# Cross-attention: the first batch's first stacked-key placement moved from the sync queue to the gpsimd queue, with its own semaphore

A Trainium2 kernel in raw Bass, reviewed for correctness before it was run.

## The reference

~~~python
import numpy as np
import jax
import jax.numpy as jnp
def _softmax(x, axis=-1):
    return jax.nn.softmax(x, axis=axis)
def _gelu(x):
    return jax.nn.gelu(x, approximate=True)
def _silu(x):
    return jax.nn.silu(x)
def _sigmoid(x):
    return jax.nn.sigmoid(x)
def _layernorm(x, axis=-1, eps=1e-05):
    m = jnp.mean(x, axis=axis, keepdims=True)
    v = jnp.var(x, axis=axis, keepdims=True)
    return (x - m) / jnp.sqrt(v + eps)
def _scatter_add(tgt, idx, src, axis=0):
    return tgt.at[idx].add(src)
def _segment_sum(src, seg, n):
    return jax.ops.segment_sum(src, seg, n)
kernel_name = 'mk_decoder_preln_d1_seqx_r2_e878f8'
def setup_inputs(seed: int=0):
    np.random.seed(seed)
    _w = jnp.asarray
    def _rec_inputs():
        import jax
        import jax.numpy as jnp
        _rk = jax.random.key(seed)
        x = -0.0003929 + 0.9999 * jax.random.normal(jax.random.fold_in(_rk, 1), (16, 224, 512), jnp.float32)
        _lenS = 224 - jax.random.randint(jax.random.fold_in(_rk, 7), (16,), 0, max(1, 224 // 4) + 1, jnp.int32)
        _lenS2 = 750 - jax.random.randint(jax.random.fold_in(_rk, 8), (16,), 0, max(1, 750 // 4) + 1, jnp.int32)
        _ctx_768P = jax.random.normal(jax.random.fold_in(_rk, 11), (16, 16, 384), jnp.float32)
        _ctx_768c = jax.random.dirichlet(jax.random.fold_in(_rk, 511), 0.3 * jnp.ones((16,), jnp.float32), (16, 750))
        _ctx_768t = jnp.einsum('bsk,bkd->bsd', _ctx_768c, _ctx_768P)
        _ctx_768t = _ctx_768t * jax.lax.rsqrt(jnp.mean(jnp.square(_ctx_768t)) + 1e-12) * 0.953939
        ctx_768 = 0.00095986 + 0.999812 * (_ctx_768t + 0.3 * jax.random.normal(jax.random.fold_in(_rk, 611), (16, 750, 384), jnp.float32))
        _validS = jnp.arange(224)[None, :] < _lenS[:, None]
        _validS2 = jnp.arange(750)[None, :] < _lenS2[:, None]
        _causal = jnp.tril(jnp.ones((224, 224), dtype=bool))
        mask_BxS2_bf1 = jnp.ones((16, 750), dtype=bool)
        return (x, ctx_768, mask_BxS2_bf1)
    x, ctx_768, mask_BxS2_bf1 = _rec_inputs()
    def _L0_attn_setup():
        import jax, jax.numpy as jnp
        import numpy as np
        B, T, D = (1, 2048, 512)
        H, KD, VD = (16, 64, 64)
        MIN_THETA, MAX_THETA = (1.0, 10000.0)
        def _sin_cos(t, d, dtype):
            half = d // 2
            p = jnp.arange(half, dtype=dtype) / (half - 1)
            thetas = MIN_THETA * (MAX_THETA / MIN_THETA) ** p
            pos = jnp.arange(t, dtype=dtype)[:, None] / thetas[None, :]
            return (jnp.sin(pos), jnp.cos(pos))
        def _rope(x, sin, cos):
            d = x.shape[-1] // 2
            x_hi, x_lo = (x[..., :d], x[..., d:])
            y_lo = x_lo * cos + x_hi * sin
            y_hi = x_hi * cos - x_lo * sin
            return jnp.concatenate([y_lo, y_hi], axis=-1)
        key = jax.random.key(seed)
        k0, k1, k2 = jax.random.split(key, 3)
        x = jax.random.normal(k0, (B, T, D), dtype=jnp.float32)
        W_in = jax.random.normal(k1, ((2 * KD + VD) * H, D), dtype=jnp.float32) * 0.02
        b_in = jnp.zeros(((2 * KD + VD) * H,), dtype=jnp.float32)
        W_out = jax.random.normal(k2, (D, H * VD), dtype=jnp.float32) * 0.02
        b_out = jnp.zeros((D,), dtype=jnp.float32)
        return {'x': x, 'W_in': W_in, 'b_in': b_in, 'W_out': W_out, 'b_out': b_out}
    _L0_attn_all = _L0_attn_setup()
    _L0_attn_in = {k: v for k, v in _L0_attn_all.items() if k in ('W_in', 'b_in', 'W_out', 'b_out')}
    del _L0_attn_all
    def _L0_xattn_setup():
        import jax, jax.numpy as jnp
        import numpy as np
        DIM = 512
        CTX_DIM = 384
        HEADS = 16
        key = jax.random.key(seed)
        ks = jax.random.split(key, 7)
        B, N, M = (4, 2048, 128)
        x = jax.random.normal(ks[0], (B, N, DIM), dtype=jnp.float32)
        context = jax.random.normal(ks[1], (B, M, CTX_DIM), dtype=jnp.float32)
        context_mask = jnp.ones((B, M), dtype=bool)
        s_d = 1.0 / np.sqrt(DIM)
        s_c = 1.0 / np.sqrt(CTX_DIM)
        Wq = jax.random.normal(ks[2], (DIM, DIM), dtype=jnp.float32) * s_d
        Wk = jax.random.normal(ks[3], (CTX_DIM, DIM), dtype=jnp.float32) * s_c
        Wv = jax.random.normal(ks[4], (CTX_DIM, DIM), dtype=jnp.float32) * s_c
        Wo = jax.random.normal(ks[5], (DIM, DIM), dtype=jnp.float32) * s_d
        return {'x': x, 'context': context, 'context_mask': context_mask, 'Wq': Wq, 'Wk': Wk, 'Wv': Wv, 'Wo': Wo}
    _L0_xattn_all = _L0_xattn_setup()
    _L0_xattn_in = {k: v for k, v in _L0_xattn_all.items() if k in ('Wq', 'Wk', 'Wv', 'Wo')}
    del _L0_xattn_all
    def _L0_ffn_setup():
        import jax, jax.numpy as jnp
        import numpy as np
        E = 8
        K = 2
        CF = 1.25
        key = jax.random.key(seed)
        kx, kr, kg, ku, kd = jax.random.split(key, 5)
        D, F = (512, 2048)
        x = jax.random.normal(kx, (4, 1024, D), dtype=jnp.float32)
        router_w = 0.02 * jax.random.normal(kr, (E, D), dtype=jnp.float32)
        wg = jax.random.normal(kg, (E, D, F), dtype=jnp.float32) / np.sqrt(D)
        wu = jax.random.normal(ku, (E, D, F), dtype=jnp.float32) / np.sqrt(D)
        wd = jax.random.normal(kd, (E, F, D), dtype=jnp.float32) / np.sqrt(F)
        return {'x': x, 'router_w': router_w, 'wg': wg, 'wu': wu, 'wd': wd}
    _L0_ffn_all = _L0_ffn_setup()
    _L0_ffn_in = {k: v for k, v in _L0_ffn_all.items() if k in ('router_w', 'wg', 'wu', 'wd')}
    del _L0_ffn_all
    return {'x': x, 'ctx_768': ctx_768, 'mask_BxS2_bf1': mask_BxS2_bf1, 'L0_attn_W_in': _L0_attn_in['W_in'], 'L0_attn_b_in': _L0_attn_in['b_in'], 'L0_attn_W_out': _L0_attn_in['W_out'], 'L0_attn_b_out': _L0_attn_in['b_out'], 'L0_xattn_Wq': _L0_xattn_in['Wq'], 'L0_xattn_Wk': _L0_xattn_in['Wk'], 'L0_xattn_Wv': _L0_xattn_in['Wv'], 'L0_xattn_Wo': _L0_xattn_in['Wo'], 'L0_ffn_router_w': _L0_ffn_in['router_w'], 'L0_ffn_wg': _L0_ffn_in['wg'], 'L0_ffn_wu': _L0_ffn_in['wu'], 'L0_ffn_wd': _L0_ffn_in['wd']}
def reference(x, ctx_768, mask_BxS2_bf1, L0_attn_W_in, L0_attn_b_in, L0_attn_W_out, L0_attn_b_out, L0_xattn_Wq, L0_xattn_Wk, L0_xattn_Wv, L0_xattn_Wo, L0_ffn_router_w, L0_ffn_wg, L0_ffn_wu, L0_ffn_wd):
    import jax
    import jax.numpy as jnp
    def _L0_attn_ref(x, W_in, b_in, W_out, b_out):
        import jax, jax.numpy as jnp
        import numpy as np
        B, T, D = (1, 2048, 512)
        H, KD, VD = (16, 64, 64)
        MIN_THETA, MAX_THETA = (1.0, 10000.0)
        def _sin_cos(t, d, dtype):
            half = d // 2
            p = jnp.arange(half, dtype=dtype) / (half - 1)
            thetas = MIN_THETA * (MAX_THETA / MIN_THETA) ** p
            pos = jnp.arange(t, dtype=dtype)[:, None] / thetas[None, :]
            return (jnp.sin(pos), jnp.cos(pos))
        def _rope(x, sin, cos):
            d = x.shape[-1] // 2
            x_hi, x_lo = (x[..., :d], x[..., d:])
            y_lo = x_lo * cos + x_hi * sin
            y_hi = x_hi * cos - x_lo * sin
            return jnp.concatenate([y_lo, y_hi], axis=-1)
        b, t, _ = x.shape
        proj = x @ W_in.T + b_in
        i1, i2 = (KD * H, 2 * KD * H)
        q = proj[..., :i1].reshape(b, t, H, KD).transpose(0, 2, 1, 3)
        k = proj[..., i1:i2].reshape(b, t, H, KD).transpose(0, 2, 1, 3)
        v = proj[..., i2:].reshape(b, t, H, VD).transpose(0, 2, 1, 3)
        sin, cos = _sin_cos(t, KD, x.dtype)
        q = _rope(q, sin, cos)
        k = _rope(k, sin, cos)
        scale = 1.0 / np.sqrt(KD)
        att = jnp.einsum('bhqd,bhkd->bhqk', q, k) * jnp.asarray(scale, x.dtype)
        mask = jnp.tril(jnp.ones((t, t), dtype=bool))
        att = jnp.where(mask[None, None], att, jnp.asarray(-jnp.inf, x.dtype))
        att = jax.nn.softmax(att, axis=-1)
        y = jnp.einsum('bhqk,bhkd->bhqd', att, v)
        y = y.transpose(0, 2, 1, 3).reshape(b, t, H * VD)
        return y @ W_out.T + b_out
    def _L0_xattn_ref(x, context, context_mask, Wq, Wk, Wv, Wo):
        import jax, jax.numpy as jnp
        import numpy as np
        DIM = 512
        CTX_DIM = 384
        HEADS = 16
        B, N, _ = x.shape
        M = context.shape[1]
        hd = DIM // HEADS
        scale = hd ** (-0.5)
        q = (x @ Wq).reshape(B, N, HEADS, hd).transpose(0, 2, 1, 3)
        k = (context @ Wk).reshape(B, M, HEADS, hd).transpose(0, 2, 1, 3)
        v = (context @ Wv).reshape(B, M, HEADS, hd).transpose(0, 2, 1, 3)
        scores = jnp.einsum('bhid,bhjd->bhij', q, k) * scale
        max_neg = -jnp.finfo(scores.dtype).max
        scores = jnp.where(context_mask[:, None, None, :], scores, max_neg)
        attn = jax.nn.softmax(scores, axis=-1)
        out = jnp.einsum('bhij,bhjd->bhid', attn, v)
        out = out.transpose(0, 2, 1, 3).reshape(B, N, DIM)
        return out @ Wo
    def _L0_ffn_ref(x, router_w, wg, wu, wd):
        import jax, jax.numpy as jnp
        import numpy as np
        E = 8
        K = 2
        CF = 1.25
        B, L, D = x.shape
        xf = x.reshape(-1, D)
        N = xf.shape[0]
        capacity = max(1, int(CF * N / E))
        logits = xf @ router_w.T
        probs = jax.nn.softmax(logits, axis=-1)
        topw, topi = jax.lax.top_k(probs, K)
        topw = topw / (topw.sum(-1, keepdims=True) + 1e-06)
        fe = topi.reshape(-1)
        fw = topw.reshape(-1)
        ft = jnp.repeat(jnp.arange(N), K)
        order = jnp.lexsort((-fw, fe))
        se, sw, st = (fe[order], fw[order], ft[order])
        counts = jax.ops.segment_sum(jnp.ones_like(se), se, num_segments=E)
        starts = jnp.cumsum(counts) - counts
        rank = jnp.arange(N * K) - starts[se]
        keep = rank < capacity
        pos = jnp.where(keep, rank, capacity)
        disp = jnp.zeros((E, capacity + 1, D), x.dtype).at[se, pos].set(xf[st])
        disp = disp[:, :capacity]
        g = jnp.einsum('ecd,edf->ecf', disp, wg)
        u = jnp.einsum('ecd,edf->ecf', disp, wu)
        eo = jnp.einsum('ecf,efd->ecd', jax.nn.silu(g) * u, wd)
        gathered = eo[se, jnp.minimum(pos, capacity - 1)]
        contrib = gathered * (sw * keep.astype(x.dtype))[:, None]
        out = jnp.zeros_like(xf).at[st].add(contrib)
        return out.reshape(B, L, D)
    x = x + _L0_attn_ref(_layernorm(x, axis=-1), L0_attn_W_in, L0_attn_b_in, L0_attn_W_out, L0_attn_b_out)
    x = x + _L0_xattn_ref(_layernorm(x, axis=-1), ctx_768, mask_BxS2_bf1, L0_xattn_Wq, L0_xattn_Wk, L0_xattn_Wv, L0_xattn_Wo)
    x = x + _L0_ffn_ref(_layernorm(x, axis=-1), L0_ffn_router_w, L0_ffn_wg, L0_ffn_wu, L0_ffn_wd)
    return x
_drawn_inputs = setup_inputs
def setup_inputs(seed=0):
    import zlib
    import numpy as np
    out = dict(_drawn_inputs(seed))
    spreads = {'L0_attn_b_in': (0.0, 0.1), 'L0_attn_b_out': (0.0, 0.1)}
    factors = {}
    for name, (base, spread) in spreads.items():
        noise = np.random.default_rng([zlib.crc32(name.encode()), seed]).standard_normal(out[name].shape)
        drawn = base * np.exp(spread * noise) if base else spread * noise
        out[name] = jnp.asarray(drawn.astype(out[name].dtype))
    for name, factor in factors.items():
        out[name] = (out[name] * factor).astype(out[name].dtype)
    return out
~~~

## The kernel before

This version passed the check below.

Parts that the change does not touch are left out, as marked.

~~~python
import concourse.bass as bass
from concourse import mybir
from contextlib import ExitStack
import numpy as np
F32 = mybir.dt.float32
F32R = mybir.dt.float32r
I32 = mybir.dt.int32
U32 = mybir.dt.uint32
ALU = mybir.AluOpType
ACT = mybir.ActivationFunctionType
AX = mybir.AxisListType
B, T, D = 16, 224, 512
N = B * T
P = 128
HT = T // 2
KD = D // P
EPS = 1e-5
SH, SD = 16, 64
SG = SH // 4
SV = SH * SD
NEG = -3.0e38
def mm3(pe, out, lhs, rhs, first, last):
# ... lines 23 to 30 left out
PAIRS = SH // 2
SLN_STEPS = 2 + 2 + 3 + 9 + 2
class Opening:
    def __init__(self, c, nc):
        W = KD * 3 * SV
        base = nc.sbuf_base
        arena = c.enter_context(nc.sbuf_tensor("arena", [P, 2 * W + 4 * D], F32))
        def place(name, at, shape, dt=F32):
            return nc.alloc_sbuf_tensor_at(name, shape, dt, offset=base + 4 * at)
        KQ, KC = KD * D, CD * D
        self.win_hi, self.win_lo = (place(f"win_{n}", i * W, [P, KD, 3 * SV], F32R) for i, n in enumerate(("hi", "lo")))
        self.wq = [place(f"wq{i}", i * KQ, [P, KD, D], F32R) for i in range(2)]
        self.wk = [place(f"wk{i}", 2 * KQ + i * KC, [P, CD, D], F32R) for i in range(2)]
# ... lines 44 to 49 left out
        at += KB * C
        self.xt, self.xres = (place(n, at + i * 2 * D, [HT, 2, D]) for i, n in enumerate(("x_xt", "x_xres")))
        at += 4 * D
        self.raws = [place("x_raw0", at, [P, KD, D]), place("x_raw1", at + KQ, [P, CD, D]), raw_v]
# ... lines 54 to 58 left out
        self.mk8 = place("mk8", at + D, [P, S2], mybir.dt.uint8)
        self.xres1, self.xn1 = (place(n, 2 * W + i * 2 * D, [HT, 2, D]) for i, n in enumerate(("xres", "xn")))
        self.pt[0] = place("x_pt0", 2 * W, [KR, 3, 2 * T])
        self.part = place("part", 2 * W + block, [KR, 2 * T])
        self.rz = place("x_rz", 2 * W + block + 2 * T, [P, T])
        self.ident = c.enter_context(nc.sbuf_tensor("ident", [P, P], F32))
        def sem(name):
            return c.enter_context(nc.semaphore(name))
# ... lines 67 to 71 left out
def self_attention(nc, x, ctx, cmask, w_in, b_in, w_out, b_out, w_q, w_k, w_v, router_w, cst, x1, x1n, obias, op):
    with ExitStack() as outer:
        def sb(stack, name, shape, dt=F32):
            return stack.enter_context(nc.sbuf_tensor(name, shape, dt))
        def sem(name):
            return outer.enter_context(nc.semaphore(name))
# ... lines 78 to 121 left out
        with ExitStack() as c:
            NATS, BANKS_W = 14, 6
# ... lines 124 to 128 left out
            ps = [c.enter_context(nc.psum_tensor(f"w_ps{i}", [P, 512], F32)) for i in range(BANKS_W)]
            psB, psO = (c.enter_context(nc.psum_tensor(n, [P, 512], F32)) for n in ("w_psB", "w_psO"))
# ... lines 131 to 206 left out
        with ExitStack() as c:
# ... lines 208 to 220 left out
            pj = c.enter_context(nc.psum_tensor("pj", [P, 512], F32))
            pv = [c.enter_context(nc.psum_tensor(f"pv{i}", [P, 512], F32)) for i in range(2)]
            psS = [c.enter_context(nc.psum_tensor(f"psS{i}", [P, 512], F32)) for i in range(2)]
            psT = [c.enter_context(nc.psum_tensor(f"psT{i}", [P, 512], F32)) for i in range(2)]
            psY = c.enter_context(nc.psum_tensor("psY", [P, 512], F32))
# ... lines 226 to 233 left out
            SWAPS = [(0, 32), (32, 0), (64, 96), (96, 64)]
# ... lines 235 to 245 left out
            with nc.Block() as block:
                @block.sync
                def _(sp):
# ... lines 249 to 272 left out
                    def open_cross():
                        sp.wait_ge(v_full, 4 * B)
                        for i, w in enumerate((w_q, w_k, w_v)):
                            sp.dma_start(op.raws[i][:], w.rearrange("(k p) n -> p k n", p=P)).then_inc(op.w_loaded[i], 16)
                        sp.dma_start(op.mk8[:], cmask[0:1, :].to_broadcast((P, S2))).then_inc(op.m_loaded, 16)
# ... lines 278 to 631 left out
KB = 6
KR = S2 // KB
CD = C // P
XH, XD = 16, 32
HALF = S2 // 2
KHALF = (slice(0, 374), slice(374, 750))
SHALF = (slice(0, 376), slice(374, 750))
BIG = float(2.0 ** 100)
UNITS = ("K10 V04 M1_0 K11 Q2 V05 Q3 M0_0 X0 X1 "
         "K20 V10 M1_1 K21 V11 V12 V13 N0 M0_1 N1 O0 L "
         "K30 M1_2 O1 K31 V14 V15 C00 C10 Q0 C20 M0_2 C01 Q1 C11 "
         "K00 C21 V00 M1_3 K01 V01 V02 V03 M0_3").split()
U_PRE = "X0 X1 C00 C10 C20 C01 C11 C21 Q0 Q1 K00 K01 V00 V01 V02 V03".split()
U_FIRST = [n for n in UNITS if n not in ("M1_0", "O0", "O1", "N0", "N1", "L")]
U_SECOND = [n for n in UNITS if n not in ("N0", "N1", "L")]
U_LAST = [n for n in UNITS if n[0] not in "XC" and n not in ("Q0", "Q1", "K00", "K01", "V00", "V01", "V02", "V03")]
U_LAST = U_LAST + "M1_4 N0_14 N1_14 L_14 N0_15 N1_15 L_15".split()
BANKS = 3
class Bank:
    def __init__(self, at, b, per_batch):
        self.bank = at % BANKS
        self.n = at + b * per_batch
        self.before = at // BANKS + b * (per_batch // BANKS)
        self.after = self.before + 1
def unit_of(b, name):
    if isinstance(b, int) and b == -1:
# ... lines 658 to 677 left out
E = 8
RLN_STEPS = 2 + 2 + 3
NEWTON_STEPS = 3 * 4 + 2
def cross_attention(nc, x1, x1n, ctx, cmask, w_o, router_w, cst, x2, rows_w, logits, op):
    with ExitStack() as outer:
        def sb(stack, name, shape, dt=F32):
            return stack.enter_context(nc.sbuf_tensor(name, shape, dt))
        def sem(name):
            return outer.enter_context(nc.semaphore(name))
        wq, wk, wv, wo, ident, rw = op.wq, op.wk, op.wv, op.wo, op.ident, op.rw
        rwT = sb(outer, "rwT", [P, KD, E])
        with ExitStack() as c:
# ... lines 690 to 692 left out
            qT = [sb(c, f"qT{i}", [P, KD, T], F32R) for i in range(2)]
            kT = [[sb(c, f"kT{p}{i}", [P, S2], F32R) for i in range(2)] for p in range(2)]
            k_st = [sb(c, f"k_st{i}", [P, S2], F32R) for i in range(8)]
            v = sb(c, "x_v", [KR, KB, D])
            ones = sb(c, "x_ones", [KR, XD])
            valid = sb(c, "valid", [P, 1])
            mk = sb(c, "mk", [P, S2])
            mx = sb(c, "x_mx", [HT, 4, 2])
            less = sb(c, "x_less", [P, 1])
            pt = [op.pt[0], sb(c, "x_pt1", [KR, 3, 2 * T]), op.pt[2], op.pt[3]]
            part, yT, rz = op.part, op.yT, op.rz
            ptsum = [sb(c, f"ptsum{i}", [KR, T]) for i in range(8)]
            xr = sb(c, "x_xr", [HT, 2, D])
            xrT = [sb(c, "x_xrT0", [P, KD, HT]), op.xrT1]
            stats, mv, lnw = sb(c, "x_stats", [HT, 2, 6]), sb(c, "x_mv", [HT, 2, 2]), sb(c, "x_lnw", [HT, 8])
            pj = [c.enter_context(nc.psum_tensor(f"x_pj{i}", [P, 512], F32)) for i in range(BANKS)]
            psS = c.enter_context(nc.psum_tensor("x_psS", [P, 2, 512], F32))
            psE = [c.enter_context(nc.psum_tensor(f"x_psE{i}", [P, 512], F32)) for i in range(2)]
            psYZ = c.enter_context(nc.psum_tensor("x_psYZ", [P, 512], F32))
            psY, psZ = psYZ[:, 0:T], psYZ[:, T:2 * T]
            gate, filled, zeroed, stored, rw_turned, rw_out, wo_loaded = (
                sem("x_" + n) for n in ("gate", "filled", "zeroed", "stored", "rw_turned", "rw_out", "wo_loaded"))
            x_loaded, c_loaded, m_loaded, xres_loaded = op.x_loaded, op.c_loaded, op.m_loaded, op.xres_loaded
            pj_full, hi_done, s_full, s_taken, m_high, valid_done = (
                sem("x_" + n) for n in ("pj_full", "hi_done", "s_full", "s_taken", "m_high", "valid_done"))
            st_full, exp_done, y_full, z_full, recip, y_ready, mask_step, parted, pt_summed = (
                sem("x_" + n) for n in ("st_full", "exp_done", "y_full", "z_full", "recip", "y_ready", "mask_step", "parted", "pt_summed"))
            rln, xr_ready, xr_stored = (sem("x_" + n) for n in ("rln", "xr_ready", "xr_stored"))
            newton = sem("x_newton")
            last_sum, last_out, last_added = (sem("x_" + n) for n in ("last_sum", "last_out", "last_added"))
            last_norm = sem("x_last_norm")
            pj_free = [sem(f"x_pj_free{i}") for i in range(BANKS)]
            k_placed = [sem(f"k_placed{j}") for j in range(4)]
            q_placed = [sem(f"q_placed{j}") for j in range(2)]
            xv = x1.rearrange("(b h p) d -> b p h d", p=HT, h=2)
            nv = x1n.rearrange("(b h p) d -> b p h d", p=HT, h=2)
            ov = x2.rearrange("(b h p) d -> b p h d", p=HT, h=2)
            rv = rows_w.rearrange("(b h p) d -> b p h d", p=HT, h=2)[:, :, :, 0:D]
            cv = ctx.rearrange("b (k p) d -> b p k d", p=KR)
            def at(view, b, pat):
                return view[b] if isinstance(b, int) else view[bass.ds(b, 1)].rearrange(pat)
            def below(n, k):
                return isinstance(n, int) and n < k
            def k_mult(g):
                return 16 * (4 if g < 2 else 3)
            def placed(b, g):
                return 224 * b + (64, 128, 176, 224)[g]
            def all_batches(e, body):
                body(0, True, False)
                body(1, False, False)
                with e.Fori(2, B - 1) as b:
                    body(b, False, False)
                body(B - 1, False, True)
            with nc.Block() as block:
                @block.sync
                def _(sp):
                    def load_x(b, turned=None):
                        if turned is not None:
                            hold(sp, gate, pj_full, turned.n + 1)
                        sp.dma_start(xt[:], at(nv, b, "o p h d -> (o p) h d")).then_inc(x_loaded, 16)
                    def load_ctx(b):
                        if not below(b, 1):
                            hold(sp, gate, mask_step, 3 * b)
                        sp.dma_start(ctxt[:], at(cv, b, "o p k d -> (o p) k d")).then_inc(c_loaded, 16)
                        sp.dma_start(mk8[:], cmask[b:b + 1, :].to_broadcast((P, S2)) if isinstance(b, int)
                                     else cmask[bass.ds(b, 1), :].to_broadcast((P, S2))).then_inc(m_loaded, 16)
                    def load_res(b):
                        if not below(b, 1):
                            hold(sp, gate, stored, 16 * b)
                            hold(sp, gate, xr_ready, 2 * b)
                        sp.dma_start(xres[:], at(xv, b, "o p h d -> (o p) h d")).then_inc(xres_loaded, 16)
                    def store(b, u):
                        hold(sp, gate, pj_free[u.bank], u.after)
                        sp.dma_start(at(ov, b, "o p h d -> (o p) h d"), xres[:]).then_inc(stored, 16)
                    def store_rows(b):
                        hold(sp, gate, xr_ready, 2 * b + 2)
                        sp.dma_start(at(rv, b, "o p h d -> (o p) h d"), xr[:]).then_inc(xr_stored, 16)
                    def place_k(t, b, g, units):
                        for u in units:
                            hold(sp, gate, pj_free[u.bank], u.after)
                        if g == 0:
                            hold(sp, gate, mask_step, 3 * b + 3)
                        if below(t, 1):
                            sp.wait_ge(zeroed, 1)
                        for j in range(4):
                            if not below(t, 2):
                                hold(sp, gate, st_full, 12 * t - 21 + 3 * j)
                            elif isinstance(t, int) and t == 1:
                                sp.wait_ge(s_full, 2 * j + 1)
                            slot, src = k_st[4 * (g % 2) + j], kT[g % 2]
                            rows = slice(32 * j, 32 * j + 32)
                            sp.dma_start(slot[0:32, :].bitcast(F32), src[0][rows, :].bitcast(F32)).then_inc(k_placed[j], 16)
                            sp.dma_start(slot[32:64, :].bitcast(F32), src[1][rows, :].bitcast(F32)).then_inc(k_placed[j], 16)
                            sp.dma_start(slot[64:96, :].bitcast(F32), src[0][rows, :].bitcast(F32)).then_inc(k_placed[j], 16)
                            if g < 2:
                                sp.dma_start(slot[96:97, :].bitcast(F32), mk[96:97, :]).then_inc(k_placed[j], 16)
                    def place_q(b, half, units):
                        for u in units:
                            hold(sp, gate, pj_free[u.bank], u.after)
                        if not below(b, 1):
                            hold(sp, gate, st_full, 48 * b - 24 + 24 * half)
                        for j in range(4):
                            rows = slice(32 * j, 32 * j + 32)
                            for s, p in enumerate((0, 0, 1)):
                                sp.dma_start(q_st[32 * s:32 * s + 32, 8 * half + j:8 * half + 8:4, :].bitcast(F32),
                                             qT[p][rows, 2 * half:2 * half + 2, :].bitcast(F32)).then_inc(q_placed[half], 16)
                    load_x(1, unit_of(-1, "X1"))
                    sp.dma_start(wo[:], w_o.rearrange("(k p) n -> p k n", p=P)).then_inc(wo_loaded, 16)
                    sp.wait_ge(op.stored, 16 * B)
                    sp.wait_ge(op.n_stored, 16 * B)
                    place_q(0, 0, [unit_of(-1, "Q0"), unit_of(-1, "Q1")])
                    place_k(0, 0, 0, [unit_of(-1, "K00"), unit_of(-1, "K01")])
                    def body(b, first, last, more):
                        t = 4 * b
                        if not last:
                            load_ctx(b + 1)
                        place_k(t + 1, b, 1, [unit_of(b, "K10"), unit_of(b, "K11")])
                        place_q(b, 1, [unit_of(b, "Q2"), unit_of(b, "Q3")])
                        if not below(b, 2):
# ... lines 812 to 817 left out
                        if not first:
                            store(b - 1, unit_of(b, "O1"))
                        if not last:
                            place_q(b + 1, 0, [unit_of(b, "Q0"), unit_of(b, "Q1")])
                        if not last:
                            place_k(t + 4, b + 1, 0, [unit_of(b, "K00"), unit_of(b, "K01")])
                    body(0, True, False, True)
                    body(1, False, False, True)
                    with sp.Fori(2, B - 2) as b:
                        body(b, False, False, True)
                    body(B - 2, False, False, False)
                    body(B - 1, False, True, False)
                    load_res(B - 1)
                    store_rows(B - 2)
                    sp.wait_ge(last_added, 2)
                    sp.dma_start(ov[B - 1], xres[:]).then_inc(stored, 16)
                    sp.wait_ge(xr_ready, 2 * B - 1)
                    sp.wait_ge(last_norm, 1)
                    sp.dma_start(rv[B - 1], xr[:]).then_inc(xr_stored, 16)
                    hold(sp, gate, stored, 16 * B)
                    hold(sp, gate, xr_stored, 16 * B)
                @block.gpsimd
                def _(pool):
                    fills = [(ones[:], 1.0), (less[:], -1.0), (less[96:97, :], 0.0)]
                    fills += [(k[96:99, :].bitcast(F32), 1.0) for k in k_st]
                    for n, (f, value) in enumerate(fills):
                        pool.memset(f, value).then_inc(filled, 1)
                        pool.wait_ge(filled, n + 1)
                    pool.nop().then_inc(zeroed, 1)
                    def sum_blocks(t, g, heads=range(4)):
                        for j in heads:
                            n, out = 4 * t + j, ptsum[4 * (g % 2) + j]
                            pool.wait_ge(exp_done, 3 * n + 3)
                            pool.tensor_tensor(part[:], pt[j][:, 0, :], pt[j][:, 1, :], ALU.add).then_inc(parted, 1)
                            pool.wait_ge(parted, 2 * n + 1)
                            pool.tensor_tensor(part[:], part[:], pt[j][:, 2, :], ALU.add).then_inc(parted, 1)
                            if j == 0 and not below(t, 2):
                                hold(pool, gate, z_full, t - 1)
                            pool.wait_ge(parted, 2 * n + 2)
                            pool.tensor_tensor(out[:], part[:, 0:T], part[:, T:2 * T], ALU.add).then_inc(pt_summed, 1)
                            pool.wait_ge(pt_summed, n + 1)
                    def root(b, i):
                        k = NEWTON_STEPS * b
                        a, y, w, shift = (lnw[:, 2 * i:2 * i + 2] for i in range(4))
                        if i == 0:
                            hold(pool, gate, rln, RLN_STEPS * b + RLN_STEPS)
                        pool.tensor_tensor(a, y, y, ALU.mult).then_inc(newton, 1)
                        pool.wait_ge(newton, k + 4 * i + 1)
                        pool.tensor_tensor(a, a, w, ALU.mult).then_inc(newton, 1)
                        hold(pool, gate, newton, k + 4 * i + 2)
                        pool.tensor_scalar(a, a, -0.5, 1.5, ALU.mult, ALU.add).then_inc(newton, 1)
                        pool.wait_ge(newton, k + 4 * i + 3)
                        pool.tensor_tensor(y, a, y, ALU.mult).then_inc(newton, 1)
                        hold(pool, gate, newton, k + 4 * i + 4)
                        if i == 2:
                            pool.tensor_scalar(shift, mv[:, :, 0], -1.0, None, ALU.mult).then_inc(newton, 1)
                            pool.wait_ge(newton, k + 13)
                            pool.tensor_tensor(shift, shift, y, ALU.mult).then_inc(newton, 1)
                            pool.wait_ge(newton, k + 14)
# ... lines 877 to 885 left out
                def _(pe):
                    def bank(u):
                        if not (isinstance(u.before, int) and u.before == 0):
                            pe.wait_ge(pj_free[u.bank], u.before)
                        return pj[u.bank]
                    def done(u):
                        pe.wait_ge(pj_free[u.bank], u.after)
                    def turn_x(u, b, h):
                        pe.wait_ge(x_loaded, 16 * b + 16)
# ... lines 895 to 954 left out
                    def scores(t, g, j, h):
# ... lines 956 to 958 left out
                        for s in range(2):
                            m = pe.matmul(psS[0:HT, s, 0:376], q_st[0:97, head, h * HT:(h + 1) * HT],
                                          k_st[4 * (g % 2) + j][0:97, SHALF[s]], start=True, stop=True)
                        m.then_inc(s_full, 1)
                    def shifted(t, g, j, units):
                        for i in units:
# ... lines 965 to 967 left out
                            for s in range(2):
                                r = 2 * i + s
                                m = pe.matmul(psE[(j + i) % 2][0:KR, s * T:(s + 1) * T],
                                              k_st[4 * (g % 2) + j][0:99, r * KR:(r + 1) * KR],
                                              q_st[0:99, 4 * g + j, :], start=True, stop=True)
                            m.then_inc(st_full, 1)
# ... lines 974 to 1002 left out
                    project_q(unit_of(-1, "Q1"), 1)
                    project_k(unit_of(-1, "K00"), 0, 0, unit_of(-1, "C00"), unit_of(-1, "C10"))
                    project_k(unit_of(-1, "K01"), 0, 1, unit_of(-1, "C11"))
                    for r in range(4):
                        project_v(unit_of(-1, f"V0{r}"), 0, r)
# ... lines 1008 to 1010 left out
                    def body(b, first, last):
# ... lines 1012 to 1062 left out
                                    project_v(U("V01"), 0, 1)
                            elif j == 2:
                                if g == 0:
                                    project_q(U("Q3"), 3)
                                elif g == 1:
                                    project_v(U("V13"), 1, 3)
                                    if old:
                                        turn_rows(U("N0"), b - 2, 0)
                                elif g == 2 and not last:
                                    project_q(U("Q0"), 0, U("X0"))
                                    turn_ctx(U("C20"), b + 1, 2, 0)
                                elif g == 3 and not last:
                                    project_v(U("V03"), 0, 3)
                            else:
                                if g == 0 and not last:
                                    turn_x(U("X1"), b + 1, 1)
                                elif g == 1:
                                    if not first:
                                        project_out(U("O0"), b - 1, 0)
                                    if old:
                                        route(U("L"), U("N0"), U("N1"))
                                elif g == 2 and not last:
                                    project_q(U("Q1"), 1)
                                    turn_ctx(U("C11"), b + 1, 1, 1)
                        for g in range(4):
                            n, prev, gp = t + g, not (first and g == 0), (g + 3) % 4
                            if g % 2 == 0:
                                pe.wait_ge(q_placed[g // 2], 192 * b + 192)
                            for j in range(4):
                                pe.wait_ge(k_placed[j], placed(b, g))
                                scores(n, g, j, 0)
                                if prev:
                                    if j == 0:
                                        done(U(f"M0_{gp}") if g else unit_of(b - 1, "M0_3"))
                                    elif j == 2:
                                        done(U(f"M1_{g}"))
                                    shifted(n - 1, gp, j, (0, 1))
                                first_gap(g, j)
                                if prev:
                                    shifted(n - 1, gp, j, (2,))
                                scores(n, g, j, 1)
                                second_gap(g, j)
                            if prev:
                                if g == 1:
                                    done(U("V05"))
                                elif g == 3:
                                    done(U("V15"))
                                values(n - 1, gp)
                    all_batches(pe, body)
                    def last_project(h, k):
                        m = pe.matmul(psS[0:HT, h, :], yT[:, k, h * HT:(h + 1) * HT], wo[:, k, :], start=(k == 0), stop=(k == KD - 1))
                        if k == KD - 1:
                            m.then_inc(last_out, 1)
                    n, last = 4 * B, lambda name: unit_of(B - 1, name)
                    done(last("M0_3"))
                    shifted(n - 1, 3, 0, range(3))
                    turn_max(last("M1_4"), n - 1, 1)
                    totals(n - 2, 2)
                    turn_rows(last("N0_14"), B - 2, 0)
# ... lines 1122 to 1142 left out
                def _(act):
# ... lines 1144 to 1160 left out
                    def high_k(u, b, g, s):
                        if s == 0 and not below(4 * b + g, 2):
                            for j in range(4):
                                act.wait_ge(k_placed[j], placed(b, g - 2) if g > 1 else placed(b - 1, g + 2))
                        o, cols = full(u), KHALF[s]
                        act.activation(kT[g % 2][0][:, cols], o[:, 0:cols.stop - cols.start], ACT.Copy).then_inc(hi_done, 1)
                    def out_v(u, half, r):
                        o = full(u)
                        act.activation(v[:, r, half * 256:half * 256 + 256], o[0:KR, 0:256], ACT.Copy).then_inc(pj_free[u.bank], 1)
                    def high_max(u, g, i):
                        o = full(u)
# ... lines 1172 to 1174 left out
                    def mask(b, i):
                        if i == 0:
                            if not below(b, 1):
                                for j in range(4):
                                    act.wait_ge(k_placed[j], placed(b - 1, 1))
                            act.wait_ge(m_loaded, 16 * b + 16)
                            act.activation(mk[:], mk8[:], ACT.Copy).then_inc(mask_step, 1)
                        elif i == 1:
                            act.wait_ge(valid_done, b + 1)
                            act.wait_ge(mask_step, 3 * b + 1)
                            act.activation(mk[96:97, :], mk[96:97, :], ACT.Copy, scale=BIG, bias=-BIG).then_inc(mask_step, 1)
                        else:
                            act.wait_ge(mask_step, 3 * b + 2)
                            act.activation(mk[96:97, :], mk[96:97, :], ACT.Copy, scale=valid[96:97, :]).then_inc(mask_step, 1)
                    def normalise(b, halves=range(2)):
                        if isinstance(b, int) and b == B - 1:
# ... lines 1191 to 1198 left out
                    def out_rows(u, h):
                        o = full(u)
                        act.activation(xrT[h][:], o[:, 0:4 * HT].rearrange("p (k t) -> p k t", k=KD), ACT.Copy).then_inc(pj_free[u.bank], 1)
                    def out_logits(u, b):
                        o = full(u)
                        dst = logits[:, 2 * b:2 * b + 2, :] if isinstance(b, int) else logits[:, bass.ds(2 * b, 2), :]
                        act.activation(dst, o[0:HT, 0:2 * E].rearrange("p (h e) -> p h e", h=2), ACT.Copy).then_inc(pj_free[u.bank], 1)
                    def exps(t, j, units):
                        n = 4 * t + j
# ... lines 1208 to 1330 left out
                def _(dve):
                    def any_key(b):
                        dve.wait_ge(mask_step, 3 * b + 1)
                        dve.tensor_reduce(valid[:], mk[:], AX.X, ALU.max).then_inc(valid_done, 1)
                    def hi_ready(b, name):
                        dve.wait_ge(hi_done, split_no(b, name) + 1)
                    def low_x(b, h):
# ... lines 1338 to 1340 left out
                        dve.tensor_tensor(xT[1][:, :, cols], pj[u.bank][:, 0:4 * HT].rearrange("p (k t) -> p k t", k=KD),
                                          xT[0][:, :, cols].bitcast(F32), ALU.subtract).then_inc(pj_free[u.bank], 1)
                    def low_ctx(b, k, s):
                        u = unit_of(b, f"C{k}{s}")
                        hi_ready(b, f"C{k}{s}")
                        cols = slice(s * HALF, (s + 1) * HALF)
                        dve.tensor_tensor(cT[1][:, k, cols], pj[u.bank][:, 0:HALF], cT[0][:, k, cols].bitcast(F32),
                                          ALU.subtract).then_inc(pj_free[u.bank], 1)
                    def low_q(b, i):
                        u = unit_of(b, f"Q{i}")
                        hi_ready(b, f"Q{i}")
                        dve.scalar_tensor_tensor(qT[1][:, i, :], pj[u.bank][:, 0:T], valid[:, 0:1], qT[0][:, i, :].bitcast(F32),
                                                 ALU.mult, ALU.subtract).then_inc(pj_free[u.bank], 1)
                    def low_k(b, g, s):
                        u, cols = unit_of(b, f"K{g}{s}"), KHALF[s]
                        hi_ready(b, f"K{g}{s}")
                        dve.tensor_tensor(kT[g % 2][1][:, cols], pj[u.bank][:, 0:cols.stop - cols.start],
                                          kT[g % 2][0][:, cols].bitcast(F32), ALU.subtract).then_inc(pj_free[u.bank], 1)
                    def maximum(t, j, h):
                        dve.wait_ge(s_full, 8 * t + 2 * j + h + 1)
                        dve.tensor_reduce(mx[:, j, h:h + 1], psS[0:HT, :, 0:376], AX.XY, ALU.max).then_inc(s_taken, 1)
                    def low_max(u, n, g, i):
                        dve.wait_ge(m_high, n)
                        rows = q_st[96:99, 4 * g + 2 * i:4 * g + 2 * i + 2, :]
                        dve.scalar_tensor_tensor(rows, pj[u.bank][96:99, 0:2 * T].rearrange("p (j t) -> p j t", j=2),
                                                 less[96:99, 0:1], rows.bitcast(F32), ALU.mult, ALU.add).then_inc(pj_free[u.bank], 1)
                    def invert(t, i):
                        dve.wait_ge(z_full, t + 1)
# ... lines 1369 to 1375 left out
                    def residual(u, b, h):
                        dve.wait_ge(xres_loaded, 16 * b + 16)
                        dve.wait_ge(pj_full, u.n + 1)
                        dve.tensor_tensor(xres[:, h, :], pj[u.bank][0:HT, :], xres[:, h, :], ALU.add).then_inc(pj_free[u.bank], 1)
                    def router_norm(b, part, units=None):
                        k = RLN_STEPS * b + (10 if isinstance(b, int) and b == B - 1 else 0)
                        a, y, w, shift = (lnw[:, 2 * i:2 * i + 2] for i in range(4))
                        if part == 0:
                            for h in range(2):
                                if units is None:
                                    dve.wait_ge(last_added, h + 1)
                                else:
                                    hold(dve, gate, pj_free[units[h].bank], units[h].after)
                                dve.bn_stats(stats[:, h, :], xres[:, h, :]).then_inc(rln, 1)
                        elif part == 1:
# ... lines 1391 to 1520 left out
                    dve.wait_ge(pj_full, u.n + 1)
                    dve.tensor_copy(xrT[1][:], pj[u.bank][:, 0:4 * HT].rearrange("p (k t) -> p k t", k=KD)).then_inc(pj_free[u.bank], 1)
BF16 = mybir.dt.bfloat16
F = 2048
CAP = int(1.25 * N / E)
SLOT_TILES = -(-CAP // P)
REST = CAP - (SLOT_TILES - 1) * P
SLOTS = [P] * (SLOT_TILES - 1) + [REST]
HALF_D, HALF_P = D // 2, P // 2
assert REST <= HALF_P
NT = N // HT
XW = D + E
FT = F // P
RADIX_STEPS = 15
C_SAME, C_BEFORE, C_IOTA, C_HI, C_SIDE, C_TOK, C_DESC, C_BITS = 1024, 1152, 1280, 1408, 1415, 1416, 1480, 1488
C_END = C_BITS + 4 * RADIX_STEPS + 4
# ... lines 1537 to 1556 left out
TABLE_AT = range(4, 4 + E - 2)
RING = FT // 2
def experts(nc, out, w_g, w_u, w_d, cst, rows_w, logits):
    with ExitStack() as c:
        def sb(name, shape, dt=F32):
            return c.enter_context(nc.sbuf_tensor(name, shape, dt))
        def sem(name):
            return c.enter_context(nc.semaphore(name))
        def psum(name):
            return c.enter_context(nc.psum_tensor(name, [P, 512], F32))
# ... lines 1567 to 1604 left out
        S = {n: sem("e_" + n) for n in names}
        first_rows = [sem(f"first_rows{t}") for t in range(SLOT_TILES)]
        names = ("c_loaded", "step", "shifted", "exped", "sorted", "w_ready", "w_stored", "w_turned", "counted", "summed", "totals",
                 "carried", "placed", "pos_turned", "one_ready", "one_used", "tabled", "same_ready")
        c_loaded, step, shifted, exped, sorted_, w_ready, w_stored, w_turned, counted, summed, totals, carried, placed, pos_turned, \
            one_ready, one_used, tabled, same_ready = (sem("g_" + n) for n in names)
        CH = CAP // 2
# ... lines 1612 to 1614 left out
        G = 16 * SLOT_TILES
        TURN_AT = FT - SLOT_TILES
# ... lines 1617 to 1626 left out
        with nc.Block() as block:
            @block.sync
            def _(sp):
                def sl(view, e, dims):
                    return view[e] if isinstance(e, int) else view[bass.ds(e, 1)].rearrange(dims)
                def fetch_up(e, f, i, first):
                    n = FT * e + f
                    cols = slice(f * P, f * P + P) if isinstance(f, int) else bass.ds(f * P, P)
                    for k, (m, src, dst) in enumerate((("g", w_g, raw_g), ("u", w_u, raw_u))):
                        if not first:
                            hold(sp, S["gate"], S["gu_lo"], 2 * n - 3 + k)
# ... lines 1638 to 1731 left out
            def _(pe):
# ... lines 1733 to 1744 left out
                pe.matmul(psC[:, 8:9], const(C_BEFORE, P), run_eq[:, T - 1:T], start=False, stop=True).then_inc(carried, 1)
                pe.wait_ge(placed, 1)
                for i in range(2):
                    m = pe.transpose(psP[0:HT, i * P:(i + 1) * P], pos[:, i * HT:(i + 1) * HT], ident[:])
# ... lines 1749 to 1908 left out
            def _(dve):
# ... lines 1910 to 1976 left out
                done(dve.scalar_tensor_tensor(run_eq[:], run_eq[:], CAP + 0.5, run_eq[:], ALU.is_lt, ALU.mult))
                dve.tensor_tensor(pos[:], pos[:], run_eq[:], ALU.add).then_inc(placed, 1)
                dve.wait_ge(pos_turned, 1)
                at = psP[0:HT, 0:2 * P].rearrange("p (h c) -> p h c", h=2)
# ... lines 1981 to 2096 left out
def decoder_layer(nc, x, ctx, cmask, w_in, b_in, w_out, b_out, w_q, w_k, w_v, w_o, router_w, w_g, w_u, w_d, cst, out):
    x1 = nc.dram_tensor("after_self_attention", [N, D], F32, kind="Internal").ap()
    rows_w = nc.dram_tensor("expert_rows", [N, XW], F32, kind="Internal").ap()
    flat = out.rearrange("b t d -> (b t) d")
    x1n = nc.dram_tensor("after_self_attention_normed", [N, D], F32, kind="Internal").ap()
    with ExitStack() as c:
        keep = c.enter_context(nc.sbuf_tensor("obias_logits", [HT, D], F32))
# ... lines 2104 to 2109 left out
INPUTS = ["x", "ctx_768", "mask_BxS2_bf1", "L0_attn_W_in", "L0_attn_b_in", "L0_attn_W_out", "L0_attn_b_out",
          "L0_xattn_Wq", "L0_xattn_Wk", "L0_xattn_Wv", "L0_xattn_Wo",
          "L0_ffn_router_w", "L0_ffn_wg", "L0_ffn_wu", "L0_ffn_wd"]
def kernel(**inputs):
# ... lines 2114 to 2120 left out
    args = [nc.dram_tensor(name, a.shape, mybir.dt.from_np(a.dtype), kind="ExternalInput").ap() for name, a in arrays.items()]
    args.append(nc.dram_tensor("out_0", [B, T, D], F32, kind="ExternalOutput").ap())
# ... lines 2123 to 2125 left out
~~~

## The change

Before the first scores of the cross-attention can start, the sync queue has to issue the query placement and then the four stacked-key copies for head slot 0. The change lets gpsimd, which is idle at that point, issue the four copies that fill `k_st[0]` for head slot 0 of the first group, counted on a new semaphore `k_first`. The sync queue skips that slot for `t == 0`. The PE waits for `k_first` on its first trip, and afterwards for `k_placed[0]` lowered by the 64 counts that are no longer posted there.

~~~diff
--- before.py
+++ after.py
@@ -722,8 +722,9 @@
             last_sum, last_out, last_added = (sem("x_" + n) for n in ("last_sum", "last_out", "last_added"))
             last_norm = sem("x_last_norm")
             pj_free = [sem(f"x_pj_free{i}") for i in range(BANKS)]
             k_placed = [sem(f"k_placed{j}") for j in range(4)]
+            k_first = sem("x_k_first")
             q_placed = [sem(f"q_placed{j}") for j in range(2)]
             xv = x1.rearrange("(b h p) d -> b p h d", p=HT, h=2)
             nv = x1n.rearrange("(b h p) d -> b p h d", p=HT, h=2)
             ov = x2.rearrange("(b h p) d -> b p h d", p=HT, h=2)
@@ -778,8 +779,10 @@
                             if not below(t, 2):
                                 hold(sp, gate, st_full, 12 * t - 21 + 3 * j)
                             elif isinstance(t, int) and t == 1:
                                 sp.wait_ge(s_full, 2 * j + 1)
+                            if j == 0 and below(t, 1):
+                                continue
                             slot, src = k_st[4 * (g % 2) + j], kT[g % 2]
                             rows = slice(32 * j, 32 * j + 32)
                             sp.dma_start(slot[0:32, :].bitcast(F32), src[0][rows, :].bitcast(F32)).then_inc(k_placed[j], 16)
                             sp.dma_start(slot[32:64, :].bitcast(F32), src[1][rows, :].bitcast(F32)).then_inc(k_placed[j], 16)
@@ -843,8 +846,15 @@
                     for n, (f, value) in enumerate(fills):
                         pool.memset(f, value).then_inc(filled, 1)
                         pool.wait_ge(filled, n + 1)
                     pool.nop().then_inc(zeroed, 1)
+                    for u in (unit_of(-1, "K00"), unit_of(-1, "K01")):
+                        pool.wait_ge(pj_free[u.bank], u.after)
+                    pool.wait_ge(mask_step, 3)
+                    for s, p in enumerate((0, 1, 0)):
+                        pool.dma_start(k_st[0][32 * s:32 * s + 32, :].bitcast(F32),
+                                       kT[0][p][0:32, :].bitcast(F32)).then_inc(k_first, 16)
+                    pool.dma_start(k_st[0][96:97, :].bitcast(F32), mk[96:97, :]).then_inc(k_first, 16)
                     def sum_blocks(t, g, heads=range(4)):
                         for j in heads:
                             n, out = 4 * t + j, ptsum[4 * (g % 2) + j]
                             pool.wait_ge(exp_done, 3 * n + 3)
@@ -1088,9 +1098,12 @@
                             n, prev, gp = t + g, not (first and g == 0), (g + 3) % 4
                             if g % 2 == 0:
                                 pe.wait_ge(q_placed[g // 2], 192 * b + 192)
                             for j in range(4):
-                                pe.wait_ge(k_placed[j], placed(b, g))
+                                if j == 0 and g == 0 and first:
+                                    pe.wait_ge(k_first, 64)
+                                else:
+                                    pe.wait_ge(k_placed[j], placed(b, g) - (64 if j == 0 else 0))
                                 scores(n, g, j, 0)
                                 if prev:
                                     if j == 0:
                                         done(U(f"M0_{gp}") if g else unit_of(b - 1, "M0_3"))
~~~

## The check

The check is the build for the chip, then a run in the instruction-level simulator with its race detector on. The run must end, and the outputs must be finite and agree with the reference within bounds. The ways it can end:

A. it passes
B. a data race: two accesses to the same memory (SBUF, PSUM or DRAM) that nothing orders, a PSUM bank conflict among them
C. a semaphore race: a wait that different increments can meet, or an increment or clear that is not ordered with a wait and can change what the wait sees
D. deadlock or hang: instructions wait on each other for ever, whether the build finds the cycle, the simulator stops, or the run times out
E. NaN or inf turns up in an output or on the way
F. wrong values: finite, but they differ from the reference by more than the check allows
G. a read of memory that was never written or still holds another tile's data, or an access out of bounds
H. the build refuses the kernel: no space, an operand or instruction that the hardware rules do not allow, or a check of the builder such as low-precision accumulation
I. the chip stops the program with an error

## The review, before the run

**The new copies.** Gpsimd waits `pj_free` for K00 and K01 at `u.after`, the same condition SP used. DVE's `low_k` posts that count only after it has waited on `hi_done`, so both halves of `kT[0]` are finished. `mask_step >= 3` covers row 96 of `mk`. The memsets of `k_st` precede on the same queue, each followed by a wait on `filled`. Source and destination are both F32 views, so there is no cast. Safe.

**`k_first`.** Four DMAs of 16 make 64, and the PE waits for the full 64. Only `b = 0, g = 0, j = 0` uses it. Safe.

**Reuse of `k_st[0]`.** The next writer is `place_k` at `t = 2`, which holds on `st_full >= 12*2 - 21 = 3`. That count comes from PE matmuls that follow the `k_first` wait. Ordered.

**Reuse of `kT[0]` at K20.** ACT waits `k_placed[0] >= 64`, which now means that `t = 1` has landed. SP issues that copy after `s_full >= 1`, and that score follows `k_first`. Ordered through the chain, and reachable: `t = 1` needs only K10, K11 and the first score.

**Gpsimd progress.** Its waits need K00, K01 and the first mask, none of which depends on `sum_blocks`. No cycle there.

**Counts on `k_placed[0]`.** This is the place that deserves the least trust. The skip removes 64 counts for good. `k_mult` and `placed` describe groups of 64, 64, 48 and 48:

| after placement | `k_placed[1..3]` | `k_placed[0]` now |
|---|---|---|
| t = 0 | 64 | 0 |
| t = 1 | 128 | 64 |
| t = 2 | 176 | 112 |
| t = 3 | 224 | 160 |

The PE was adjusted: `placed(b, g) - (64 if j == 0 else 0)` asks for 64, 112 and 160. It is not the only waiter. ACT has two more places, both looping over `for j in range(4)`, and neither is in the diff.

- `high_k`: `act.wait_ge(k_placed[j], placed(b, g - 2) if g > 1 else placed(b - 1, g + 2))`
- `mask`: `act.wait_ge(k_placed[j], placed(b - 1, 1))`

Take `high_k` for K30 in batch 0. With `4*b + g = 3`, `below(3, 2)` is false, so the wait runs with `placed(0, 1) = 128`. For `j = 0` the semaphore stands at 64 + 48 = 112 once `t = 2` is placed. Only `t = 3`'s copies can raise it further.

Those copies are behind `place_k`'s first lines, `for u in units: hold(sp, gate, pj_free[u.bank], u.after)`. For group 3 the units must be K30 and K31. K30's bank is freed by `low_k`, which waits for the `hi_done` that this same `high_k` posts after its wait.

ACT therefore waits for SP, SP for DVE, and DVE for ACT. The PE soon stops as well, because it waits for work that ACT does.

If ACT reaches `mask(1, 0)` earlier in its order, it asks for the same 128 and stops there. Nothing in the shown code posts to `k_placed[0]` outside `place_k`.

K20 escapes because its target of 64 is met by `t = 1`. So the first group and much of the second run normally, and the stall comes while batch 0 is still running.

**Other outcomes.** No wrong value can reach an output first, since the ACT waits became stricter and not looser. One additional semaphore and four SBUF-to-SBUF DMAs on gpsimd should build. The adjusted PE target in the `Fori` body stays linear in `b`.

Chances: A 3%, B 2%, C 2%, D 90%, E 0.5%, F 1%, G 0.5%, H 0.5%, I 0.5%.

Forecast: D

## The result

The version deadlocked.

~~~text
DeadlockException: Deadlock detected!
simulate(): machine quiescent with 46 timeline(s) still parked — deadlock:
  core 0 I-10664: parked on SemWait { wait: SyncWait { sync_type: semaphore, id: 174, ant_name: Some("x_s_full"), wait_mode: sem_ge_imm, wait_value: Some(14), wait_reg: None }, receive_overhead_ns: 7 }
  core 0 I-10666: parked on DeviceAcquire { device: Engine { engine: DVE, component: WAIT_STAGE }, role: OTHER, parts: DeviceParts { mask: 65535, mode: 0 } }
  core 0 I-10668: parked on DeviceAcquire { device: Engine { engine: DVE, component: WAIT_STAGE }, role: OTHER, parts: DeviceParts { mask: 65535, mode: 0 } }
  core 0 I-10670: parked on DeviceAcquire { device: Engine { engine: DVE, component: WAIT_STAGE }, role: OTHER, parts: DeviceParts { mask: 65535, mode: 0 } }
  core 0 I-10672: parked on DeviceAcquire { device: Engine { engine: DVE, component: WAIT_STAGE }, role: OTHER, parts: DeviceParts { mask: 65535, mode: 0 } }
  core 0 I-10674: parked on DeviceAcquire { device: Engine { engine: DVE, component: WAIT_STAGE }, role: OTHER, parts: DeviceParts { mask: 65535, mode: 0 } }
  core 0 I-10676: parked on DeviceAcquire { device: Engine { engine: DVE, component: WAIT_STAGE }, role: OTHER, parts: DeviceParts { mask: 65535, mode: 0 } }
  core 0 I-10678: parked on DeviceAcquire { device: Engine { engine: DVE, component: WAIT_STAGE }, role: OTHER, parts: DeviceParts { mask: 65535, mode: 0 } }
  core 0 I-10680: parked on DeviceAcquire { device: Engine { engine: DVE, component: WAIT_STAGE }, role: OTHER, parts: DeviceParts { mask: 65535, mode: 0 } }
  core 0 I-10688: parked on DeviceAcquire { device: Engine { engine: DVE, component: ISSUE_QUEUE }, role: OTHER, parts: DeviceParts { mask: 65535, mode: 0 } }
  core 0 I-4471: parked on SemWait { wait: SyncWait { sync_type: semaphore, id: 178, ant_name: Some("x_st_full"), wait_mode: sem_ge_imm, wait_value: Some(9), wait_reg: None }, receive_overhead_ns: 0 }
  core 0 I-5203: parked on SemWait { wait: SyncWait { sync_type: semaphore, id: 179, ant_name: Some("x_exp_done"), wait_mode: sem_ge_imm, wait_value: Some(9), wait_reg: None }, receive_overhead_ns: 35 }
  core 0 I-5205: parked on DeviceAcquire { device: Engine { engine: Pool, component: WAIT_STAGE }, role: OTHER, parts: DeviceParts { mask: 65535, mode: 0 } }
  core 0 I-5207: parked on DeviceAcquire { device: Engine { engine: Pool, component: WAIT_STAGE }, role: OTHER, parts: DeviceParts { mask: 65535, mode: 0 } }
  core 0 I-5209: parked on DeviceAcquire { device: Engine { engine: 
~~~

## The repair

A later version passed the same check. Against the failing version:

~~~diff
--- before.py
+++ after.py
@@ -1168,34 +1168,37 @@
                         if i == 0:
                             act.wait_ge(valid_done, b + 1)
                         if i in (0, 2) and not below(b, 1):
                             act.wait_ge(q_placed[i // 2], 192 * b)
                         o = full(u)
                         act.activation(qT[0][:, i, :], o[:, 0:T], ACT.Copy, scale=valid[:, 0:1]).then_inc(hi_done, 1)
                     def high_k(u, b, g, s):
                         if s == 0 and not below(4 * b + g, 2):
                             for j in range(4):
-                                act.wait_ge(k_placed[j], placed(b, g - 2) if g > 1 else placed(b - 1, g + 2))
+                                if j == 0 and g == 2 and below(b, 1):
+                                    act.wait_ge(k_first, 64)
+                                else:
+                                    act.wait_ge(k_placed[j], (placed(b, g - 2) if g > 1 else placed(b - 1, g + 2)) - (0 if j else 64))
                         o, cols = full(u), KHALF[s]
                         act.activation(kT[g % 2][0][:, cols], o[:, 0:cols.stop - cols.start], ACT.Copy).then_inc(hi_done, 1)
                     def out_v(u, half, r):
                         o = full(u)
                         act.activation(v[:, r, half * 256:half * 256 + 256], o[0:KR, 0:256], ACT.Copy).then_inc(pj_free[u.bank], 1)
                     def high_max(u, g, i):
                         o = full(u)
                         act.activation(q_st[96:99, 4 * g + 2 * i:4 * g + 2 * i + 2, :],
                                        o[96:99, 0:2 * T].rearrange("p (j t) -> p j t", j=2), ACT.Identity,
                                        bias=ident[96:99, 96:97], scale=ident[96:99, 98:99]).then_inc(m_high, 1)
                     def mask(b, i):
                         if i == 0:
                             if not below(b, 1):
                                 for j in range(4):
-                                    act.wait_ge(k_placed[j], placed(b - 1, 1))
+                                    act.wait_ge(k_placed[j], placed(b - 1, 1) - (0 if j else 64))
                             act.wait_ge(m_loaded, 16 * b + 16)
                             act.activation(mk[:], mk8[:], ACT.Copy).then_inc(mask_step, 1)
                         elif i == 1:
                             act.wait_ge(valid_done, b + 1)
                             act.wait_ge(mask_step, 3 * b + 1)
                             act.activation(mk[96:97, :], mk[96:97, :], ACT.Copy, scale=BIG, bias=-BIG).then_inc(mask_step, 1)
                         else:
                             act.wait_ge(mask_step, 3 * b + 2)
                             act.activation(mk[96:97, :], mk[96:97, :], ACT.Copy, scale=valid[96:97, :]).then_inc(mask_step, 1)
~~~

## Which parts matter

Each of these was run through the same check:

- only the part of the repair at lines 1177 to 1177 (from `act.wait_ge(k_placed[j], placed(b, g - 2) if g > 1 else placed(b - 1, `) of the failing version: deadlocked, as before
- only the part of the repair at lines 1192 to 1192 (from `act.wait_ge(k_placed[j], placed(b - 1, 1))`) of the failing version: deadlocked, as before

## Why

**The fault.** `place_k` now runs `if j == 0 and below(t, 1): continue`, so the 64 counts that t = 0 used to post on `k_placed[0]` go to `k_first` instead. From then on `k_placed[0]` runs 64 below `k_placed[1..3]`: 64 after t = 1, 112 after t = 2, 160 after t = 3. The change lowered the PE's targets to match. Two waits on ACT still loop over `for j in range(4)` with the old totals:

- `mask`: `act.wait_ge(k_placed[j], placed(b - 1, 1))`, which for b = 1 asks for 128.
- `high_k`: `placed(b, g - 2) if g > 1 else placed(b - 1, g + 2)`, which for K30 in batch 0 also asks for 128.

In both, 128 used to mean that t = 1 had landed. On `k_placed[0]` only the t = 3 copies can now reach it. Those need K30 and K31 freed, and `st_full` at 12·3 − 21 = 15. For K30 this is circular at once: `high_k` waits for copies of its own result.

**The message.** `x_s_full` at 14 is DVE's `8 * t + 2 * j + h + 1` with t = 1, j = 2, h = 1. The PE therefore never completed that score. `x_exp_done` at 9 is Pool's `3 * n + 3` with n = 2, that is t = 0, j = 2.

`x_st_full` at 9 fits SP's `12 * t - 21 + 3 * j` with t = 2, j = 2. I-4471 is numbered below Pool's I-5203, and the sync block is written before the gpsimd block, so it is most likely SP's. That count comes from `shifted(n - 1, gp, j, (2,))` in the PE's trip g = 1, j = 2, just before the missing score.

**Who waits for whom.** In SP's run, the t = 2 copies for j = 0 and 1 have been issued, which allows at most 112 on `k_placed[0]`. SP then stands at j = 2. The copies that would lift the count to 128 need a `st_full` of 15, which lies beyond the 9 it is waiting for. The PE must post that 9. It must already have passed `done(U(f"M1_{g}"))` in this trip: in the passing version the 14th score comes only after that bank is freed, so DVE's `low_max` stands ahead of the wait at which DVE is parked. What most likely holds the PE is the reuse of the two `psE` tiles that ACT's `exps` read, or a `pj` bank that ACT frees as in `out_v`; the lines that would show which are left out. An ACT stopped at 128 closes the loop: ACT waits for SP, SP for the PE, and the PE for work that ACT does.

The position favours `mask(1, 0)` as the first stop. V13 is projected in a gap of this same trip, the printed lines of that gap show no K30 after it, and K30 follows V13 in `UNITS`, so K30 had most likely not been projected. The stale wait in `high_k` stands before its `full(u)`, so this favours the mask without proving it.

**The repair.** It takes 64 off the j = 0 target in both ACT waits, so each again means the same group of copies. K20 in batch 0 would become 64 − 64 = 0, which orders nothing. It therefore waits on `k_first` for 64, the real completion of the t = 0 copies. This is a cure: every target now matches what is posted, and no needed ordering is dropped. The mask's place after gpsimd's copy of `mk` also follows from the PE's `k_first` wait and SP's `s_full` wait before the t = 1 copies.

Repairing line 1177 alone still deadlocked, and so did repairing line 1192 alone. Each stale wait is enough by itself, and both edits are needed. K20's old target of 64 was reachable through t = 1. Its switch to `k_first` keeps the ordering once the subtraction is made.

**Not settled.** The list breaks off before any ACT or PE entry. Which ACT wait stopped first, and which PE wait it held, is inferred. The messages of the two partial runs are not printed.

## On a chip

It would hang on a chip as well, since the missing counts are never posted by any engine. The Trainium skill's "Debugging Trainium Hangs" gives an unsatisfiable set of semaphore waits as a cause of kernel hangs; no chip run was made.

## The review in hindsight

The forecast was right and rested on the right step: after tabulating `k_placed[0]` against `k_placed[1..3]`, the review listed every other waiter on the semaphore and found the two in `high_k` and `mask` that the diff did not touch. The repair changes exactly those two.

What the review left open is the order of the two stops. The review built its main cycle on K30 and left `mask(1, 0)` as "If ACT reaches `mask(1, 0)` earlier in its order". The DVE wait for `s_full` 14 puts the PE at t = 1, j = 2, no later than the trip that projects V13 and so most likely ahead of K30. That makes the mask the likelier first stop. ACT's order is in left-out lines, so the review could not have decided this. Its "the first group and much of the second run normally" agrees with the message.

## What to carry to other kernels

When some increments of a running semaphore are moved to another semaphore, every later total on the old one shifts for good. List all waiters on every engine, including those that wait only to reuse a buffer, and recompute each target. A target that is too high may still be met by the next group's copies, as K20's was here, so check each waiter on its own for whether the count it needs depends on its own result. A lowered target no longer covers the moved increments. Where the waiter also needed those, most plainly where the target falls to zero, check that a wait on the new semaphore or another chain of waits still orders it after them.
